# Replacing the shared conditional wait helper with direct semaphore waits and a small predicate on all five engines

A Trainium2 kernel in raw Bass, reviewed for correctness before it was run.

## The reference

~~~python
import numpy as np
import jax
import jax.numpy as jnp
def _softmax(x, axis=-1):
    return jax.nn.softmax(x, axis=axis)
def _gelu(x):
    return jax.nn.gelu(x, approximate=True)
def _silu(x):
    return jax.nn.silu(x)
def _sigmoid(x):
    return jax.nn.sigmoid(x)
def _layernorm(x, axis=-1, eps=1e-05):
    m = jnp.mean(x, axis=axis, keepdims=True)
    v = jnp.var(x, axis=axis, keepdims=True)
    return (x - m) / jnp.sqrt(v + eps)
def _scatter_add(tgt, idx, src, axis=0):
    return tgt.at[idx].add(src)
def _segment_sum(src, seg, n):
    return jax.ops.segment_sum(src, seg, n)
kernel_name = 'mk_adj_resnorm_d1_adj_r2_0d219b'
def setup_inputs(seed: int=0):
    np.random.seed(seed)
    _w = jnp.asarray
    def _rec_inputs():
        import jax
        import jax.numpy as jnp
        _gk = jax.random.key(seed)
        x = -0.000929 + 1 * jax.random.normal(jax.random.fold_in(_gk, 1), (8, 2048, 64), jnp.float32)
        _a = jax.random.bernoulli(jax.random.fold_in(_gk, 2), 0.0078125, (8, 2048, 2048))
        _a = jnp.logical_or(_a, jnp.swapaxes(_a, -1, -2))
        _a = jnp.logical_or(_a, jnp.eye(2048, dtype=bool))
        _af = _a.astype(jnp.float32)
        _af = _af * jax.random.uniform(jax.random.fold_in(_gk, 3), (8, 2048, 2048), jnp.float32, 0.05, 1)
        adj = _af
        return (x, adj)
    x, adj = _rec_inputs()
    def _L0_gnn_setup():
        import jax, jax.numpy as jnp
        import numpy as np
        B, N, C, R = (4, 2048, 64, 16)
        EPS = 1e-12
        key = jax.random.key(seed)
        k_x, k_w, k_u = jax.random.split(key, 3)
        x = jax.random.normal(k_x, (B, N, C), dtype=jnp.float32)
        W = jax.random.uniform(k_w, (B, N, N), dtype=jnp.float32)
        U = 0.01 * jax.random.normal(k_u, (N, R), dtype=jnp.float32)
        w_scale = jnp.asarray(1.0, dtype=jnp.float32)
        return {'x': x, 'W': W, 'U': U, 'w_scale': w_scale}
    _L0_gnn_all = _L0_gnn_setup()
    _L0_gnn_in = {k: v for k, v in _L0_gnn_all.items() if k in ('U', 'w_scale')}
    del _L0_gnn_all
    return {'x': x, 'adj': adj, 'L0_gnn_U': _L0_gnn_in['U'], 'L0_gnn_w_scale': _L0_gnn_in['w_scale']}
def reference(x, adj, L0_gnn_U, L0_gnn_w_scale):
    import jax
    import jax.numpy as jnp
    def _L0_gnn_ref(x, W, U, w_scale):
        import jax, jax.numpy as jnp
        import numpy as np
        B, N, C, R = (4, 2048, 64, 16)
        EPS = 1e-12
        Ws = 0.5 * (W + jnp.swapaxes(W, -1, -2))
        A = jax.nn.sigmoid(U @ U.T)
        K = Ws * A[None, :, :]
        deg = jnp.maximum(K.sum(axis=-1), EPS)
        d = jax.lax.rsqrt(deg)
        K = K * d[:, :, None] * d[:, None, :]
        return w_scale * jnp.einsum('bnm,bmc->bnc', K, x)
    x = _layernorm(x + _L0_gnn_ref(x, adj, L0_gnn_U, L0_gnn_w_scale), axis=-1)
    return x
_drawn_inputs = setup_inputs
def setup_inputs(seed=0):
    import zlib
    import numpy as np
    out = dict(_drawn_inputs(seed))
    spreads = {}
    factors = {'L0_gnn_U': 64.0}
    for name, (base, spread) in spreads.items():
        noise = np.random.default_rng([zlib.crc32(name.encode()), seed]).standard_normal(out[name].shape)
        drawn = base * np.exp(spread * noise) if base else spread * noise
        out[name] = jnp.asarray(drawn.astype(out[name].dtype))
    for name, factor in factors.items():
        out[name] = (out[name] * factor).astype(out[name].dtype)
    return out
~~~

## The kernel before

This version passed the check below.

~~~python
from contextlib import ExitStack
import concourse.bass as bass
from concourse import mybir
F32 = mybir.dt.float32
ALU = mybir.AluOpType
ACT = mybir.ActivationFunctionType
AX = mybir.AxisListType
B, N, C, R = 8, 2048, 64, 16
P = 128
SB = 512
KB = SB // P
NT = N // P
DEG_EPS = 1e-12
LN_EPS = 1e-5
UNITS = [(0, 1), (2, 3), (0, 3), (1, 2), (0, 0), (1, 1), (2, 2), (3, 3), (0, 2), (1, 3)]
DOUBLED = 2
SUPERUNITS = [[(0, 3)], [(1, 2)], [(0, 0), (1, 1)], [(2, 2), (3, 3)], [(0, 2), (1, 3)], [(0, 1)], [(2, 3)]]
W_SLOTS = 4
MIRROR_BANKS = 4
BACK_BANKS = 2
BACK_SLOTS = 4
def first_block(I, J, k):
    return k if I == J else 0
CHUNKS = [(u, I, J, k, P * first_block(I, J, k), SB - P * first_block(I, J, k))
          for u, (I, J) in enumerate(UNITS) for k in range(KB)]
NC = len(CHUNKS)
def places():
    a_at, s_at, at, end = {}, {}, 0, 0
    for u, I, J, k, _, width in CHUNKS:
        a_at[I, J, k] = at
        at += width
        for parity in range(2):
            if parity == 1 and u >= DOUBLED:
                s_at[1, I, J, k] = s_at[0, I, J, k]
            else:
                s_at[parity, I, J, k] = end
                end += width
    return a_at, s_at, at, end
A_AT, S_AT, A_COLS, S_COLS = places()
def loads():
    out = []
    for u, (I, J) in enumerate(UNITS):
        if I != J:
            out.append((J, I, u, True))
        out.append((I, J, u, False))
    return out
LOADS = loads()
NL = len(LOADS)
LOAD_OF = {(row, col): m for m, (row, col, _, _) in enumerate(LOADS)}
assert NL % W_SLOTS == 0 and NC % MIRROR_BANKS == 0
FIRST_UNIT = {J: next((I, K) for I, K in UNITS if K == J) for J in range(N // SB)}
NCOL = sum(not (I == J and k == KB - 1) and not (k == 0 and FIRST_UNIT[J] == (I, J))
           for _, I, J, k, _, _ in CHUNKS) + sum(I == J for J, (I, _) in FIRST_UNIT.items())
def groups():
    out, n, ends = [], 0, {}
    for superunit in SUPERUNITS:
        for k in range(KB):
            natural, back = [], []
            for I, J in superunit:
                natural.append((I, J, k))
                blocks = k if I == J else KB
                if blocks:
                    back.append((I, J, k, blocks, n))
                    n += 1
            out.append((natural, back))
        for unit in superunit:
            ends[unit] = n
    return out, n, ends
GROUPS, NB, UNIT_DONE = groups()
assert NB % BACK_BANKS == 0 and NB % BACK_SLOTS == 0
def ends_of_sums():
    first, last = {}, {}
    for g, (natural, back_products) in enumerate(GROUPS):
        for kind, targets in (("natural", [J for _, J, _ in natural]), ("back", [b[0] for b in back_products])):
            for J in targets:
                first.setdefault(J, (g, kind))
                last[J] = (g, kind)
    return first, last
FIRST, LAST = ends_of_sums()
RESIDUAL_AT, DEGREES_AT, SCALE_AT, VARIANCE_AT, SHIFTS_AT = (1, 4), 2, 3, 26, 28
TURN_Y_AT, SUM_AT = 1, 3
X_LOAD_AT = LOAD_OF[0, 0]
SQUARES_AT, ROOT_AT = 2, 26
def tensor_order(mirrors, products):
    order, c, g, t_mirror, t_group = [], 0, 0, 0.0, 6.1
    while c < (NC if mirrors else 0) or g < (len(GROUPS) if products else 0):
        if g >= len(GROUPS) or not products or (mirrors and c < NC and t_mirror <= t_group):
            order.append(("mirror", c))
            t_mirror += 0.134 + CHUNKS[c][5] * 2.08e-3 + (3.0 if c == 5 else 0.0)
            c += 1
        else:
            order.append(("group", g))
            natural, back = GROUPS[g]
            t_group += sum(1.15 for _ in back) if natural[0][0] != natural[0][1] else 1.3
            g += 1
    return order
def propagate(nc, x, adj, U, w_scale, out):
    with ExitStack() as ctx:
        def sbuf(name, shape):
            return ctx.enter_context(nc.sbuf_tensor(name, shape, F32))
        def psum(name, shape):
            return ctx.enter_context(nc.psum_tensor(name, shape, F32))
        def sem(name):
            return ctx.enter_context(nc.semaphore(name))
        a_store = sbuf("a_store", [P, A_COLS])
        s_store = sbuf("s_store", [P, S_COLS])
        w_ring = sbuf("w_ring", [P, W_SLOTS, KB, SB])
        back = sbuf("back", [P, BACK_SLOTS, SB])
        colacc = sbuf("colacc", [P, N])
        x_in = [sbuf(f"x_in{i}", [P, NT, C]) for i in range(2)]
        x_scaled = sbuf("x_scaled", [P, NT, C])
        y_t = sbuf("y_t", [P, 2, SB])
        res = sbuf("res", [P, NT, C])
        ident = sbuf("ident", [P, P])
        ones = sbuf("ones", [P, 32])
        row_sums = [sbuf(f"row_sums{i}", [P, NT, KB]) for i in range(2)]
        row_sum = sbuf("row_sum", [P, NT])
        deg = sbuf("deg", [P, NT])
        deg_half = sbuf("deg_half", [P, NT])
        deg_inv = sbuf("deg_inv", [P, NT])
        d = sbuf("d", [P, NT])
        d_half = sbuf("d_half", [P, NT])
        d_scale = [sbuf(f"d_scale{i}", [P, NT]) for i in range(2)]
        w_col = sbuf("w_col", [P, 1])
        sums = sbuf("sums", [P, NT])
        neg_mean = sbuf("neg_mean", [P, NT])
        squares = sbuf("squares", [P, NT])
        var = sbuf("var", [P, NT])
        var_inv = sbuf("var_inv", [P, NT])
        rstd = sbuf("rstd", [P, NT])
        shift = sbuf("shift", [P, NT])
        u_in = res[:, :, :].rearrange("p t c -> p (t c)")[:, 0:NT * R]
        u_t = back[0:R, :, :].rearrange("p s c -> p (s c)")
        col_sums = back[:, 0, :]
        y = psum("y", [P, 2, SB])
        mirror = psum("mirror", [P, MIRROR_BANKS, SB])
        turned = psum("turned", [P, BACK_BANKS, SB])
        w_landed = [sem(f"w_landed{i}") for i in range(W_SLOTS)]
        x_landed = [sem(f"x_landed{i}") for i in range(2)]
        u_landed = sem("u_landed")
        scale_landed = sem("scale_landed")
        out_stored = sem("out_stored")
        consts_ready = sem("consts_ready")
        ident_zero = sem("ident_zero")
        rows_clear = sem("rows_clear")
        u_turned = sem("u_turned")
        u_t_ready = sem("u_t_ready")
        a_logits = sem("a_logits")
        a_ready = sem("a_ready")
        mirrored = sem("mirrored")
        summed = sem("summed")
        s_ready = sem("s_ready")
        cols_added = sem("cols_added")
        col_summed = sem("col_summed")
        col_copied = sem("col_copied")
        deg_turned = sem("deg_turned")
        row_summed = sem("row_summed")
        deg_added = sem("deg_added")
        deg_bounded = sem("deg_bounded")
        d_halved = sem("d_halved")
        d_scaled = sem("d_scaled")
        inv_ready = sem("inv_ready")
        d_ready = sem("d_ready")
        x_ready = sem("x_ready")
        s_turned = sem("s_turned")
        back_ready = sem("back_ready")
        back_used = sem("back_used")
        y_copied = sem("y_copied")
        y_turned = sem("y_turned")
        res_ready = sem("res_ready")
        mean_ready = sem("mean_ready")
        squared = sem("squared")
        var_added = sem("var_added")
        var_ready = sem("var_ready")
        rstd_ready = sem("rstd_ready")
        shift_ready = sem("shift_ready")
        normed = sem("normed")
        block = ctx.enter_context(nc.Block())
        def wait(eng, semaphore, value):
            if not isinstance(value, int) or value > 0:
                eng.wait_ge(semaphore, value)
        def col_part(parity, c):
            _, I, J, k, col0, width = CHUNKS[c]
            skip = P if I == J else 0
            if width == skip:
                return None
            at = S_AT[parity, I, J, k]
            return (col0 + skip, width - skip), s_store[:, at + skip:at + width]
        def x_count(p, parity):
            return (p - parity) * 8 + 16
        def lane(J):
            return slice(C * (J % 2), C * (J % 2) + C)
        def all_steps(eng, step):
            step(0, 0)
            step(1, 1)
            with eng.Fori(2, B - 1, 2) as b:
                step(b, 0)
                step(b + 1, 1)
            step(B, B % 2)
            step(B + 1, (B + 1) % 2)
        def has(b, lag):
            return not isinstance(b, int) or 0 <= b - lag < B
        @block.sync
        def _(sp):
            def step(b, parity):
                if not has(b, 0):
                    return
                for m, (row, col, u, _) in enumerate(LOADS):
                    before = (m - W_SLOTS) % NL
                    batch_before = b if m >= W_SLOTS else b - 1
                    if has(batch_before, 0):
                        last_chunk = KB * LOADS[before][2] + KB
                        wait(sp, mirrored if LOADS[before][3] else summed, batch_before * NC + last_chunk)
                    if m == X_LOAD_AT:
                        sp.dma_start(x_in[parity][:, :, :],
                                     x[bass.ds(b, 1), :, :].rearrange("o (t p) c -> p (o t) c", p=P))\
                            .then_inc(x_landed[parity], 16)
                    sp.dma_start(w_ring[:, m % W_SLOTS, :, :],
                                 adj[bass.ds(b, 1), row * SB:(row + 1) * SB, col * SB:(col + 1) * SB]
                                 .rearrange("o (k p) c -> p (o k) c", p=P)).then_inc(w_landed[m % W_SLOTS], 16)
            all_steps(sp, step)
            sp.wait_ge(out_stored, 16 * B)
        @block.gpsimd
        def _(pool):
            pool.memset(ident[:, :], 0.0).then_inc(ident_zero, 1)
            pool.memset(ones[:, :], 1.0).then_inc(consts_ready, 1)
            pool.wait_ge(ident_zero, 1)
            pool.affine_select(out=ident[:, :], in_=ident[:, :], compare_op=ALU.not_equal, fill=1.0, base=0,
                               pattern=[[-1, P]], channel_multiplier=1).then_inc(consts_ready, 1)
            pool.memset(colacc[:, 0:P], 0.0).then_inc(consts_ready, 1)
            def step(b, parity):
                if not has(b, 0):
                    return
                wait(pool, col_summed, b)
                count = 0
                for c, (_, I, J, k, _, _) in enumerate(CHUNKS):
                    part = col_part(parity, c)
                    if part is None or (k == 0 and FIRST_UNIT[J] == (I, J)):
                        continue
                    (first, width), chunk = part
                    acc = colacc[:, J * SB + first:J * SB + SB]
                    wait(pool, s_ready, b * NC + c + 1)
                    if k == 1 and FIRST_UNIT[J] == (I, J):
                        (first0, width0), chunk0 = col_part(parity, c - 1)
                        pool.tensor_tensor(acc, chunk0[:, width0 - width:width0], chunk, ALU.add)\
                            .then_inc(cols_added, 1)
                        if first0 < first:
                            pool.tensor_copy(colacc[:, J * SB + first0:J * SB + first], chunk0[:, 0:width0 - width])\
                                .then_inc(cols_added, 1)
                            count += 1
                    else:
                        wait(pool, cols_added, b * NCOL + count)
                        pool.tensor_tensor(acc, acc, chunk, ALU.add).then_inc(cols_added, 1)
                    count += 1
                assert count == NCOL
            all_steps(pool, step)
        @block.vector
        def _(dve):
            for i in range(2):
                dve.memset(row_sums[i][:, :, :], 0.0).then_inc(rows_clear, 1)
            dve.wait_ge(rows_clear, 2)
            dve.wait_ge(scale_landed, 16)
            def add_mirror(b, c):
                _, I, J, k, col0, width = CHUNKS[c]
                m = LOAD_OF[I, J]
                wait(dve, mirrored, b * NC + c + 1)
                if k == 0:
                    wait(dve, w_landed[m % W_SLOTS], 16 * (b * (NL // W_SLOTS) + m // W_SLOTS + 1))
                bank = mirror[:, c % MIRROR_BANKS, 0:width]
                dve.tensor_tensor(bank, bank, w_ring[:, m % W_SLOTS, k, col0:SB], ALU.add).then_inc(summed, 1)
            def times_a(b, parity, c):
                u, I, J, k, col0, width = CHUNKS[c]
                wait(dve, summed, b * NC + c + 1)
                if isinstance(b, int) and b == 0:
                    dve.wait_ge(a_ready, c + 1)
                if k == 0:
                    if u >= DOUBLED:
                        wait(dve, back_used, (b - 1) * NB + UNIT_DONE[I, J])
                    elif u == 0:
                        wait(dve, back_used, (b - 1) * NB)
                at, a0 = S_AT[parity, I, J, k], A_AT[I, J, k]
                dve.scalar_tensor_tensor(out=s_store[:, at:at + width], in0=mirror[:, c % MIRROR_BANKS, 0:width],
                                         scalar=1.0, in1=a_store[:, a0:a0 + width], op0=ALU.mult, op1=ALU.mult,
                                         accum_out=row_sums[parity][:, KB * I + k, J:J + 1]).then_inc(s_ready, 1)
            def degrees(p, parity):
                wait(dve, s_ready, (p + 1) * NC)
                dve.tensor_reduce(out=row_sum[:, :], in_=row_sums[parity][:, :, :], axis=AX.X, op=ALU.add)\
                    .then_inc(row_summed, 1)
                wait(dve, row_summed, p + 1)
                wait(dve, deg_turned, p + 1)
                by_node = turned[:, 1, :].rearrange("p (k j q) -> p j k q", k=KB, j=KB)[:, :, :, 0]
                dve.tensor_tensor(deg[:, :].rearrange("p (j k) -> p j k", j=KB), by_node,
                                  row_sum[:, :].rearrange("p (j k) -> p j k", j=KB), ALU.add).then_inc(deg_added, 1)
                wait(dve, deg_added, p + 1)
                dve.tensor_scalar(deg_half[:, :], deg[:, :], 0.5, DEG_EPS, ALU.mult, ALU.max).then_inc(deg_bounded, 1)
                wait(dve, deg_bounded, p + 1)
                dve.reciprocal(deg_inv[:, :], deg_half[:, :]).then_inc(inv_ready, 1)
            def scale_x(p, parity):
                wait(dve, d_ready, p + 1)
                dve.tensor_scalar(d_half[:, :], d[:, :], 0.5, None, ALU.mult).then_inc(d_halved, 1)
                dve.tensor_scalar(d_scale[parity][:, :], d[:, :], w_col[:, 0:1], None, ALU.mult).then_inc(d_scaled, 1)
                wait(dve, d_halved, p + 1)
                wait(dve, x_landed[parity], x_count(p, parity))
                wait(dve, back_used, p * NB)
                dve.tensor_tensor(x_scaled[:, :, :], x_in[parity][:, :, :],
                                  d_half[:, :].rearrange("p (t o) -> p t o", o=1).broadcast_to([P, NT, C]), ALU.mult)\
                    .then_inc(x_ready, 1)
            def residual(q, parity, bank):
                wait(dve, y_turned, 2 * q + bank + 1)
                if bank == 0:
                    wait(dve, out_stored, 16 * q)
                    wait(dve, d_scaled, q + 1)
                for lane_ in range(2):
                    for k in range(KB):
                        t = 2 * KB * bank + KB * lane_ + k
                        last = dve.scalar_tensor_tensor(
                            out=res[:, t, :], in0=y[:, bank, P * k + C * lane_:P * k + C * lane_ + C],
                            scalar=d_scale[parity][:, t:t + 1], in1=x_in[parity][:, t, :],
                            op0=ALU.mult, op1=ALU.add, accum_out=sums[:, t:t + 1])
                last.then_inc(res_ready, 1)
            def mean(q):
                wait(dve, res_ready, 2 * q + 2)
                dve.tensor_scalar(neg_mean[:, :], sums[:, :], -1.0 / C, None, ALU.mult).then_inc(mean_ready, 1)
            def variance(q):
                wait(dve, squared, (q + 1) * NT)
                dve.tensor_scalar(var[:, :], squares[:, :], 1.0 / C, LN_EPS, ALU.mult, ALU.add).then_inc(var_added, 1)
                wait(dve, var_added, q + 1)
                dve.reciprocal(var_inv[:, :], var[:, :]).then_inc(var_ready, 1)
            def shifts(q):
                wait(dve, rstd_ready, q + 1)
                dve.tensor_tensor(shift[:, :], neg_mean[:, :], rstd[:, :], ALU.mult).then_inc(shift_ready, 1)
            def step(b, parity):
                p, q = b - 1, b - 2
                if has(b, 0):
                    add_mirror(b, 0)
                for c in range(NC):
                    if has(b, 0):
                        if c + 1 < NC:
                            add_mirror(b, c + 1)
                        times_a(b, parity, c)
                    if c == RESIDUAL_AT[0] and has(b, 2):
                        residual(q, parity, 0)
                    if c == DEGREES_AT and has(b, 1):
                        degrees(p, 1 - parity)
                    if c == RESIDUAL_AT[1] and has(b, 2):
                        residual(q, parity, 1)
                        mean(q)
                    if c == SCALE_AT and has(b, 1):
                        scale_x(p, 1 - parity)
                    if c == VARIANCE_AT and has(b, 2):
                        variance(q)
                    if c == SHIFTS_AT and has(b, 2):
                        shifts(q)
            all_steps(dve, step)
        @block.scalar
        def _(act):
            act.dma_start(u_in, U.rearrange("(p t) r -> p (t r)", p=P)).then_inc(u_landed, 16)
            act.dma_start(w_col[:, :], w_scale.partition_broadcast(P)).then_inc(scale_landed, 16)
            by_tile = u_t.rearrange("r (p t) -> r t p", t=NT)
            act.wait_ge(u_turned, 1)
            act.activation(by_tile[:, 0:NT // 2, :], y[0:R, :, :].rearrange("r s (t p) -> r (s t) p", p=P), ACT.Copy)\
                .then_inc(u_t_ready, 1)
            act.activation(by_tile[:, NT // 2:NT, :], turned[0:R, :, :].rearrange("r s (t p) -> r (s t) p", p=P),
                           ACT.Copy).then_inc(u_t_ready, 1)
            for c, (_, I, J, k, _, width) in enumerate(CHUNKS):
                act.wait_ge(a_logits, c + 1)
                a0 = A_AT[I, J, k]
                act.activation(a_store[:, a0:a0 + width], turned[:, c % BACK_BANKS, 0:width], ACT.Sigmoid)\
                    .then_inc(a_ready, 1)
            def copy_y(q):
                wait(act, y_turned, 2 * q)
                wait(act, squared, NT * q)
                wait(act, back_used, (q + 1) * NB)
                for bank in range(2):
                    act.activation(y_t[:, bank, :], y[:, bank, :], ACT.Copy).then_inc(y_copied, 1)
            def copy_column_sums(p):
                wait(act, col_summed, p + 1)
                act.activation(col_sums, turned[:, 0, :], ACT.Copy).then_inc(col_copied, 1)
            def root_degrees(p):
                wait(act, inv_ready, p + 1)
                act.activation(d[:, :], deg_inv[:, :], ACT.Sqrt).then_inc(d_ready, 1)
            def copy_back(p, n, blocks):
                wait(act, s_turned, p * NB + n + 1)
                if n == 0:
                    wait(act, deg_turned, p + 1)
                wait(act, back_used, p * NB + n + 1 - BACK_SLOTS)
                act.activation(back[:, n % BACK_SLOTS, 0:P * blocks], turned[:, n % BACK_BANKS, 0:P * blocks],
                               ACT.Copy).then_inc(back_ready, 1)
            def square(q, t):
                if t == 0:
                    wait(act, mean_ready, q + 1)
                    wait(act, y_turned, 2 * q + 2)
                junk = y_t[:, t // 8, C * (t % 8):C * (t % 8) + C]
                act.activation(junk, res[:, t, :], ACT.Square, bias=neg_mean[:, t:t + 1],
                               accum_out=squares[:, t:t + 1]).then_inc(squared, 1)
            def root_variance(q):
                wait(act, var_ready, q + 1)
                act.activation(rstd[:, :], var_inv[:, :], ACT.Sqrt).then_inc(rstd_ready, 1)
            def normalise(q, t):
                if t == 0:
                    wait(act, shift_ready, q + 1)
                act.activation(res[:, t, :], res[:, t, :], ACT.Identity, scale=rstd[:, t:t + 1],
                               bias=shift[:, t:t + 1]).then_inc(normed, 1)
                if t == NT - 1:
                    wait(act, normed, (q + 1) * NT)
                    act.dma_start(out[bass.ds(q, 1), :, :].rearrange("o (t p) c -> p (o t) c", p=P), res[:, :, :])\
                        .then_inc(out_stored, 16)
            def step(b, parity):
                p, q = b - 1, b - 2
                if has(b, 2):
                    copy_y(q)
                if has(b, 1):
                    copy_column_sums(p)
                    root_degrees(p)
                for _, back_products in GROUPS:
                    for _, _, _, blocks, n in back_products:
                        if has(b, 1):
                            copy_back(p, n, blocks)
                        if has(b, 2):
                            if SQUARES_AT <= n < SQUARES_AT + NT:
                                square(q, n - SQUARES_AT)
                            if n == ROOT_AT:
                                root_variance(q)
                            if ROOT_AT < n <= ROOT_AT + NT // 2:
                                normalise(q, 2 * (n - ROOT_AT - 1))
                                normalise(q, 2 * (n - ROOT_AT - 1) + 1)
            all_steps(act, step)
        @block.tensor
        def _(pe):
            pe.wait_ge(consts_ready, 3)
            pe.wait_ge(u_landed, 16)
            for t in range(NT):
                bank = y if t < NT // 2 else turned
                last = pe.transpose(bank[0:R, t // KB % 2, P * (t % KB):P * (t % KB) + P], u_in[:, R * t:R * t + R],
                                    ident[:, :])
            last.then_inc(u_turned, 1)
            pe.wait_ge(u_t_ready, 2)
            def logits(c):
                _, I, J, k, col0, width = CHUNKS[c]
                if c >= BACK_BANKS:
                    pe.wait_ge(a_ready, c + 1 - BACK_BANKS)
                row = I * SB + k * P
                pe.matmul(turned[:, c % BACK_BANKS, 0:width], u_t[:, row:row + P],
                          u_t[:, J * SB + col0:J * SB + SB], start=True, stop=True).then_inc(a_logits, 1)
            def turn_mirror(b, c):
                _, I, J, k, col0, _ = CHUNKS[c]
                m = LOAD_OF[J, I]
                if k == 0:
                    wait(pe, w_landed[m % W_SLOTS], 16 * (b * (NL // W_SLOTS) + m // W_SLOTS + 1))
                wait(pe, s_ready, b * NC + c + 1 - MIRROR_BANKS)
                for j in range(col0 // P, KB):
                    last = pe.transpose(mirror[:, c % MIRROR_BANKS, P * j - col0:P * j - col0 + P],
                                        w_ring[:, m % W_SLOTS, j, P * k:P * k + P], ident[:, :])
                last.then_inc(mirrored, 1)
            def sum_columns(p):
                wait(pe, cols_added, (p + 1) * NCOL)
                wait(pe, s_ready, (p + 1) * NC)
                wait(pe, back_ready, p * NB)
                if isinstance(p, int) and p == 0:
                    pe.wait_ge(a_ready, NC)
                for J in range(KB):
                    last = pe.matmul(turned[32 * J:32 * J + 32, 0, :], ones[:, :], colacc[:, J * SB:J * SB + SB],
                                     start=True, stop=True)
                last.then_inc(col_summed, 1)
            def turn_column_sums(p):
                wait(pe, col_copied, p + 1)
                for k in range(KB):
                    last = pe.transpose(turned[:, 1, P * k:P * k + P], col_sums[:, P * k:P * k + P], ident[:, :])
                last.then_inc(deg_turned, 1)
            def turn_y(q, bank):
                wait(pe, y_copied, 2 * q + bank + 1)
                for k in range(KB):
                    last = pe.transpose(y[:, bank, P * k:P * k + P], y_t[:, bank, P * k:P * k + P], ident[:, :])
                last.then_inc(y_turned, 1)
            def turn_back(p, parity, I, J, k, blocks, n):
                wait(pe, back_ready, p * NB + n + 1 - BACK_BANKS)
                for i in range(blocks):
                    at = S_AT[parity, I, J, i] + P * (k - first_block(I, J, i))
                    last = pe.transpose(turned[:, n % BACK_BANKS, P * i:P * i + P], s_store[:, at:at + P], ident[:, :])
                last.then_inc(s_turned, 1)
            def group_turns(p, parity, g):
                for I, J, k, blocks, n in GROUPS[g][1]:
                    turn_back(p, parity, I, J, k, blocks, n)
            def group_products(p, parity, g):
                natural, back_products = GROUPS[g]
                for I, J, k in natural:
                    at, block0 = S_AT[parity, I, J, k], first_block(I, J, k)
                    pe.matmul(y[lane(J), J // 2, P * block0:SB], x_scaled[:, KB * I + k, :],
                              s_store[:, at:at + SB - P * block0], start=FIRST[J] == (g, "natural"),
                              stop=LAST[J] == (g, "natural"))
                for I, J, k, blocks, n in back_products:
                    wait(pe, back_ready, p * NB + n + 1)
                    pe.matmul(y[lane(I), I // 2, 0:P * blocks], x_scaled[:, KB * J + k, :],
                              back[:, n % BACK_SLOTS, 0:P * blocks], start=FIRST[I] == (g, "back"),
                              stop=LAST[I] == (g, "back")).then_inc(back_used, 1)
            def step(b, parity):
                p, q = b - 1, b - 2
                group = 0
                if has(b, 0) and not has(b, 1):
                    logits(0)
                    logits(1)
                for kind, n in tensor_order(has(b, 0), has(b, 1)):
                    if kind == "mirror":
                        if not has(b, 1) and n + 2 < NC:
                            logits(n + 2)
                        turn_mirror(b, n)
                    if has(b, 2) and (kind, n) == (("mirror", TURN_Y_AT) if has(b, 0) else ("group", 0)):
                        turn_y(q, 0)
                        turn_y(q, 1)
                    if has(b, 1) and (kind, n) == (("mirror", SUM_AT) if has(b, 0) else ("group", 0)):
                        sum_columns(p)
                        turn_column_sums(p)
                    if kind == "group":
                        if n == 0:
                            wait(pe, x_ready, p + 1)
                            wait(pe, res_ready, 2 * p)
                            group_turns(p, 1 - parity, 0)
                        if n + 1 < len(GROUPS):
                            group_turns(p, 1 - parity, n + 1)
                        group_products(p, 1 - parity, n)
                if has(b, 2) and not has(b, 1):
                    turn_y(q, 0)
                    turn_y(q, 1)
            all_steps(pe, step)
_INS = ["x", "adj", "L0_gnn_U", "L0_gnn_w_scale"]
def kernel(**inputs):
    import numpy as _np
    import concourse.bacc as _bacc
    from concourse import mybir as _mybir
    from concourse.bass_utils import run_bass_kernel_spmd as _run
    nc = _bacc.Bacc("TRN2", target_bir_lowering=False, num_devices=1, dynamic_dma_scratch_size=1024)
    arrays, args = {}, []
    for name in _INS:
        a = _np.ascontiguousarray(inputs[name])
        if a.ndim == 0:
            a = a.reshape(1)
        arrays[f"in_{name}_dram"] = a
        args.append(nc.dram_tensor(f"in_{name}_dram", a.shape, _mybir.dt.from_np(a.dtype), kind="ExternalInput").ap())
    out = nc.dram_tensor("out_0_dram", (B, N, C), _mybir.dt.float32, kind="ExternalOutput").ap()
    propagate(nc, *args, out)
    r = _run(nc, [arrays], core_ids=[0])
    return r.results[0]["out_0_dram"]
~~~

## The change

Most of the kernel's semaphore waits went through one helper that dropped a wait when its count was a Python integer of zero or less. This version writes each wait as a direct `wait_ge` on its engine, so the semaphore and the count can be read at the point of use. Waits whose count can reach zero or below in the first batches are guarded by `due(...)`, which makes the same test. The pool engine's running counter is renamed `done`, so that `count` can hold the value being waited on.

~~~diff
--- before.py
+++ after.py
@@ -175,11 +175,10 @@
         rstd_ready = sem("rstd_ready")
         shift_ready = sem("shift_ready")
         normed = sem("normed")
         block = ctx.enter_context(nc.Block())
-        def wait(eng, semaphore, value):
-            if not isinstance(value, int) or value > 0:
-                eng.wait_ge(semaphore, value)
+        def due(count):
+            return not isinstance(count, int) or count > 0
         def col_part(parity, c):
             _, I, J, k, col0, width = CHUNKS[c]
             skip = P if I == J else 0
             if width == skip:
@@ -209,9 +208,12 @@
                     before = (m - W_SLOTS) % NL
                     batch_before = b if m >= W_SLOTS else b - 1
                     if has(batch_before, 0):
                         last_chunk = KB * LOADS[before][2] + KB
-                        wait(sp, mirrored if LOADS[before][3] else summed, batch_before * NC + last_chunk)
+                        if LOADS[before][3]:
+                            sp.wait_ge(mirrored, batch_before * NC + last_chunk)
+                        else:
+                            sp.wait_ge(summed, batch_before * NC + last_chunk)
                     if m == X_LOAD_AT:
                         sp.dma_start(x_in[parity][:, :, :],
                                      x[bass.ds(b, 1), :, :].rearrange("o (t p) c -> p (o t) c", p=P))\
                             .then_inc(x_landed[parity], 16)
@@ -230,30 +232,32 @@
             pool.memset(colacc[:, 0:P], 0.0).then_inc(consts_ready, 1)
             def step(b, parity):
                 if not has(b, 0):
                     return
-                wait(pool, col_summed, b)
-                count = 0
+                if due(count := b):
+                    pool.wait_ge(col_summed, count)
+                done = 0
                 for c, (_, I, J, k, _, _) in enumerate(CHUNKS):
                     part = col_part(parity, c)
                     if part is None or (k == 0 and FIRST_UNIT[J] == (I, J)):
                         continue
                     (first, width), chunk = part
                     acc = colacc[:, J * SB + first:J * SB + SB]
-                    wait(pool, s_ready, b * NC + c + 1)
+                    pool.wait_ge(s_ready, b * NC + c + 1)
                     if k == 1 and FIRST_UNIT[J] == (I, J):
                         (first0, width0), chunk0 = col_part(parity, c - 1)
                         pool.tensor_tensor(acc, chunk0[:, width0 - width:width0], chunk, ALU.add)\
                             .then_inc(cols_added, 1)
                         if first0 < first:
                             pool.tensor_copy(colacc[:, J * SB + first0:J * SB + first], chunk0[:, 0:width0 - width])\
                                 .then_inc(cols_added, 1)
-                            count += 1
+                            done += 1
                     else:
-                        wait(pool, cols_added, b * NCOL + count)
+                        if due(count := b * NCOL + done):
+                            pool.wait_ge(cols_added, count)
                         pool.tensor_tensor(acc, acc, chunk, ALU.add).then_inc(cols_added, 1)
-                    count += 1
-                assert count == NCOL
+                    done += 1
+                assert done == NCOL
             all_steps(pool, step)
         @block.vector
         def _(dve):
             for i in range(2):
@@ -262,55 +266,59 @@
             dve.wait_ge(scale_landed, 16)
             def add_mirror(b, c):
                 _, I, J, k, col0, width = CHUNKS[c]
                 m = LOAD_OF[I, J]
-                wait(dve, mirrored, b * NC + c + 1)
+                dve.wait_ge(mirrored, b * NC + c + 1)
                 if k == 0:
-                    wait(dve, w_landed[m % W_SLOTS], 16 * (b * (NL // W_SLOTS) + m // W_SLOTS + 1))
+                    dve.wait_ge(w_landed[m % W_SLOTS], 16 * (b * (NL // W_SLOTS) + m // W_SLOTS + 1))
                 bank = mirror[:, c % MIRROR_BANKS, 0:width]
                 dve.tensor_tensor(bank, bank, w_ring[:, m % W_SLOTS, k, col0:SB], ALU.add).then_inc(summed, 1)
             def times_a(b, parity, c):
                 u, I, J, k, col0, width = CHUNKS[c]
-                wait(dve, summed, b * NC + c + 1)
+                dve.wait_ge(summed, b * NC + c + 1)
                 if isinstance(b, int) and b == 0:
                     dve.wait_ge(a_ready, c + 1)
                 if k == 0:
                     if u >= DOUBLED:
-                        wait(dve, back_used, (b - 1) * NB + UNIT_DONE[I, J])
+                        if due(count := (b - 1) * NB + UNIT_DONE[I, J]):
+                            dve.wait_ge(back_used, count)
                     elif u == 0:
-                        wait(dve, back_used, (b - 1) * NB)
+                        if due(count := (b - 1) * NB):
+                            dve.wait_ge(back_used, count)
                 at, a0 = S_AT[parity, I, J, k], A_AT[I, J, k]
                 dve.scalar_tensor_tensor(out=s_store[:, at:at + width], in0=mirror[:, c % MIRROR_BANKS, 0:width],
                                          scalar=1.0, in1=a_store[:, a0:a0 + width], op0=ALU.mult, op1=ALU.mult,
                                          accum_out=row_sums[parity][:, KB * I + k, J:J + 1]).then_inc(s_ready, 1)
             def degrees(p, parity):
-                wait(dve, s_ready, (p + 1) * NC)
+                dve.wait_ge(s_ready, (p + 1) * NC)
                 dve.tensor_reduce(out=row_sum[:, :], in_=row_sums[parity][:, :, :], axis=AX.X, op=ALU.add)\
                     .then_inc(row_summed, 1)
-                wait(dve, row_summed, p + 1)
-                wait(dve, deg_turned, p + 1)
+                dve.wait_ge(row_summed, p + 1)
+                dve.wait_ge(deg_turned, p + 1)
                 by_node = turned[:, 1, :].rearrange("p (k j q) -> p j k q", k=KB, j=KB)[:, :, :, 0]
                 dve.tensor_tensor(deg[:, :].rearrange("p (j k) -> p j k", j=KB), by_node,
                                   row_sum[:, :].rearrange("p (j k) -> p j k", j=KB), ALU.add).then_inc(deg_added, 1)
-                wait(dve, deg_added, p + 1)
+                dve.wait_ge(deg_added, p + 1)
                 dve.tensor_scalar(deg_half[:, :], deg[:, :], 0.5, DEG_EPS, ALU.mult, ALU.max).then_inc(deg_bounded, 1)
-                wait(dve, deg_bounded, p + 1)
+                dve.wait_ge(deg_bounded, p + 1)
                 dve.reciprocal(deg_inv[:, :], deg_half[:, :]).then_inc(inv_ready, 1)
             def scale_x(p, parity):
-                wait(dve, d_ready, p + 1)
+                dve.wait_ge(d_ready, p + 1)
                 dve.tensor_scalar(d_half[:, :], d[:, :], 0.5, None, ALU.mult).then_inc(d_halved, 1)
                 dve.tensor_scalar(d_scale[parity][:, :], d[:, :], w_col[:, 0:1], None, ALU.mult).then_inc(d_scaled, 1)
-                wait(dve, d_halved, p + 1)
-                wait(dve, x_landed[parity], x_count(p, parity))
-                wait(dve, back_used, p * NB)
+                dve.wait_ge(d_halved, p + 1)
+                dve.wait_ge(x_landed[parity], x_count(p, parity))
+                if due(count := p * NB):
+                    dve.wait_ge(back_used, count)
                 dve.tensor_tensor(x_scaled[:, :, :], x_in[parity][:, :, :],
                                   d_half[:, :].rearrange("p (t o) -> p t o", o=1).broadcast_to([P, NT, C]), ALU.mult)\
                     .then_inc(x_ready, 1)
             def residual(q, parity, bank):
-                wait(dve, y_turned, 2 * q + bank + 1)
+                dve.wait_ge(y_turned, 2 * q + bank + 1)
                 if bank == 0:
-                    wait(dve, out_stored, 16 * q)
-                    wait(dve, d_scaled, q + 1)
+                    if due(count := 16 * q):
+                        dve.wait_ge(out_stored, count)
+                    dve.wait_ge(d_scaled, q + 1)
                 for lane_ in range(2):
                     for k in range(KB):
                         t = 2 * KB * bank + KB * lane_ + k
                         last = dve.scalar_tensor_tensor(
@@ -318,17 +326,17 @@
                             scalar=d_scale[parity][:, t:t + 1], in1=x_in[parity][:, t, :],
                             op0=ALU.mult, op1=ALU.add, accum_out=sums[:, t:t + 1])
                 last.then_inc(res_ready, 1)
             def mean(q):
-                wait(dve, res_ready, 2 * q + 2)
+                dve.wait_ge(res_ready, 2 * q + 2)
                 dve.tensor_scalar(neg_mean[:, :], sums[:, :], -1.0 / C, None, ALU.mult).then_inc(mean_ready, 1)
             def variance(q):
-                wait(dve, squared, (q + 1) * NT)
+                dve.wait_ge(squared, (q + 1) * NT)
                 dve.tensor_scalar(var[:, :], squares[:, :], 1.0 / C, LN_EPS, ALU.mult, ALU.add).then_inc(var_added, 1)
-                wait(dve, var_added, q + 1)
+                dve.wait_ge(var_added, q + 1)
                 dve.reciprocal(var_inv[:, :], var[:, :]).then_inc(var_ready, 1)
             def shifts(q):
-                wait(dve, rstd_ready, q + 1)
+                dve.wait_ge(rstd_ready, q + 1)
                 dve.tensor_tensor(shift[:, :], neg_mean[:, :], rstd[:, :], ALU.mult).then_inc(shift_ready, 1)
             def step(b, parity):
                 p, q = b - 1, b - 2
                 if has(b, 0):
@@ -367,43 +375,46 @@
                 a0 = A_AT[I, J, k]
                 act.activation(a_store[:, a0:a0 + width], turned[:, c % BACK_BANKS, 0:width], ACT.Sigmoid)\
                     .then_inc(a_ready, 1)
             def copy_y(q):
-                wait(act, y_turned, 2 * q)
-                wait(act, squared, NT * q)
-                wait(act, back_used, (q + 1) * NB)
+                if due(count := 2 * q):
+                    act.wait_ge(y_turned, count)
+                if due(count := NT * q):
+                    act.wait_ge(squared, count)
+                act.wait_ge(back_used, (q + 1) * NB)
                 for bank in range(2):
                     act.activation(y_t[:, bank, :], y[:, bank, :], ACT.Copy).then_inc(y_copied, 1)
             def copy_column_sums(p):
-                wait(act, col_summed, p + 1)
+                act.wait_ge(col_summed, p + 1)
                 act.activation(col_sums, turned[:, 0, :], ACT.Copy).then_inc(col_copied, 1)
             def root_degrees(p):
-                wait(act, inv_ready, p + 1)
+                act.wait_ge(inv_ready, p + 1)
                 act.activation(d[:, :], deg_inv[:, :], ACT.Sqrt).then_inc(d_ready, 1)
             def copy_back(p, n, blocks):
-                wait(act, s_turned, p * NB + n + 1)
+                act.wait_ge(s_turned, p * NB + n + 1)
                 if n == 0:
-                    wait(act, deg_turned, p + 1)
-                wait(act, back_used, p * NB + n + 1 - BACK_SLOTS)
+                    act.wait_ge(deg_turned, p + 1)
+                if due(count := p * NB + n + 1 - BACK_SLOTS):
+                    act.wait_ge(back_used, count)
                 act.activation(back[:, n % BACK_SLOTS, 0:P * blocks], turned[:, n % BACK_BANKS, 0:P * blocks],
                                ACT.Copy).then_inc(back_ready, 1)
             def square(q, t):
                 if t == 0:
-                    wait(act, mean_ready, q + 1)
-                    wait(act, y_turned, 2 * q + 2)
+                    act.wait_ge(mean_ready, q + 1)
+                    act.wait_ge(y_turned, 2 * q + 2)
                 junk = y_t[:, t // 8, C * (t % 8):C * (t % 8) + C]
                 act.activation(junk, res[:, t, :], ACT.Square, bias=neg_mean[:, t:t + 1],
                                accum_out=squares[:, t:t + 1]).then_inc(squared, 1)
             def root_variance(q):
-                wait(act, var_ready, q + 1)
+                act.wait_ge(var_ready, q + 1)
                 act.activation(rstd[:, :], var_inv[:, :], ACT.Sqrt).then_inc(rstd_ready, 1)
             def normalise(q, t):
                 if t == 0:
-                    wait(act, shift_ready, q + 1)
+                    act.wait_ge(shift_ready, q + 1)
                 act.activation(res[:, t, :], res[:, t, :], ACT.Identity, scale=rstd[:, t:t + 1],
                                bias=shift[:, t:t + 1]).then_inc(normed, 1)
                 if t == NT - 1:
-                    wait(act, normed, (q + 1) * NT)
+                    act.wait_ge(normed, (q + 1) * NT)
                     act.dma_start(out[bass.ds(q, 1), :, :].rearrange("o (t p) c -> p (o t) c", p=P), res[:, :, :])\
                         .then_inc(out_stored, 16)
             def step(b, parity):
                 p, q = b - 1, b - 2
@@ -445,36 +456,39 @@
             def turn_mirror(b, c):
                 _, I, J, k, col0, _ = CHUNKS[c]
                 m = LOAD_OF[J, I]
                 if k == 0:
-                    wait(pe, w_landed[m % W_SLOTS], 16 * (b * (NL // W_SLOTS) + m // W_SLOTS + 1))
-                wait(pe, s_ready, b * NC + c + 1 - MIRROR_BANKS)
+                    pe.wait_ge(w_landed[m % W_SLOTS], 16 * (b * (NL // W_SLOTS) + m // W_SLOTS + 1))
+                if due(count := b * NC + c + 1 - MIRROR_BANKS):
+                    pe.wait_ge(s_ready, count)
                 for j in range(col0 // P, KB):
                     last = pe.transpose(mirror[:, c % MIRROR_BANKS, P * j - col0:P * j - col0 + P],
                                         w_ring[:, m % W_SLOTS, j, P * k:P * k + P], ident[:, :])
                 last.then_inc(mirrored, 1)
             def sum_columns(p):
-                wait(pe, cols_added, (p + 1) * NCOL)
-                wait(pe, s_ready, (p + 1) * NC)
-                wait(pe, back_ready, p * NB)
+                pe.wait_ge(cols_added, (p + 1) * NCOL)
+                pe.wait_ge(s_ready, (p + 1) * NC)
+                if due(count := p * NB):
+                    pe.wait_ge(back_ready, count)
                 if isinstance(p, int) and p == 0:
                     pe.wait_ge(a_ready, NC)
                 for J in range(KB):
                     last = pe.matmul(turned[32 * J:32 * J + 32, 0, :], ones[:, :], colacc[:, J * SB:J * SB + SB],
                                      start=True, stop=True)
                 last.then_inc(col_summed, 1)
             def turn_column_sums(p):
-                wait(pe, col_copied, p + 1)
+                pe.wait_ge(col_copied, p + 1)
                 for k in range(KB):
                     last = pe.transpose(turned[:, 1, P * k:P * k + P], col_sums[:, P * k:P * k + P], ident[:, :])
                 last.then_inc(deg_turned, 1)
             def turn_y(q, bank):
-                wait(pe, y_copied, 2 * q + bank + 1)
+                pe.wait_ge(y_copied, 2 * q + bank + 1)
                 for k in range(KB):
                     last = pe.transpose(y[:, bank, P * k:P * k + P], y_t[:, bank, P * k:P * k + P], ident[:, :])
                 last.then_inc(y_turned, 1)
             def turn_back(p, parity, I, J, k, blocks, n):
-                wait(pe, back_ready, p * NB + n + 1 - BACK_BANKS)
+                if due(count := p * NB + n + 1 - BACK_BANKS):
+                    pe.wait_ge(back_ready, count)
                 for i in range(blocks):
                     at = S_AT[parity, I, J, i] + P * (k - first_block(I, J, i))
                     last = pe.transpose(turned[:, n % BACK_BANKS, P * i:P * i + P], s_store[:, at:at + P], ident[:, :])
                 last.then_inc(s_turned, 1)
@@ -488,9 +502,9 @@
                     pe.matmul(y[lane(J), J // 2, P * block0:SB], x_scaled[:, KB * I + k, :],
                               s_store[:, at:at + SB - P * block0], start=FIRST[J] == (g, "natural"),
                               stop=LAST[J] == (g, "natural"))
                 for I, J, k, blocks, n in back_products:
-                    wait(pe, back_ready, p * NB + n + 1)
+                    pe.wait_ge(back_ready, p * NB + n + 1)
                     pe.matmul(y[lane(I), I // 2, 0:P * blocks], x_scaled[:, KB * J + k, :],
                               back[:, n % BACK_SLOTS, 0:P * blocks], start=FIRST[I] == (g, "back"),
                               stop=LAST[I] == (g, "back")).then_inc(back_used, 1)
             def step(b, parity):
@@ -511,10 +525,11 @@
                         sum_columns(p)
                         turn_column_sums(p)
                     if kind == "group":
                         if n == 0:
-                            wait(pe, x_ready, p + 1)
-                            wait(pe, res_ready, 2 * p)
+                            pe.wait_ge(x_ready, p + 1)
+                            if due(count := 2 * p):
+                                pe.wait_ge(res_ready, count)
                             group_turns(p, 1 - parity, 0)
                         if n + 1 < len(GROUPS):
                             group_turns(p, 1 - parity, n + 1)
                         group_products(p, 1 - parity, n)
~~~

## The check

The check is the build for the chip, then a run in the instruction-level simulator with its race detector on. The run must end, and the outputs must be finite and agree with the reference within bounds. The ways it can end:

A. it passes
B. a data race: two accesses to the same memory (SBUF, PSUM or DRAM) that nothing orders, a PSUM bank conflict among them
C. a semaphore race: a wait that different increments can meet, or an increment or clear that is not ordered with a wait and can change what the wait sees
D. deadlock or hang: instructions wait on each other for ever, whether the build finds the cycle, the simulator stops, or the run times out
E. NaN or inf turns up in an output or on the way
F. wrong values: finite, but they differ from the reference by more than the check allows
G. a read of memory that was never written or still holds another tile's data, or an access out of bounds
H. the build refuses the kernel: no space, an operand or instruction that the hardware rules do not allow, or a check of the builder such as low-precision accumulation
I. the chip stops the program with an error

## The review, before the run

The change should leave each engine's instruction stream as it was. The old helper emitted `wait_ge` unless the value was an integer ≤ 0. The new `due` is the same test, `not isinstance(count, int) or count > 0`. The faults to look for are a lost wait, a wait with the wrong semaphore or count, an unguarded count that can be ≤ 0, a guard on the wrong expression, or a name clash.

Constants: 10 units give NC = 40. NL = 16, so NL // W_SLOTS = 4. NB = 4+4+6+6+8+4+4 = 36. NCOL = 40−8+1 = 33.

**Waits that lost the guard**
- SP: `batch_before * NC + last_chunk` sits under `has(batch_before, 0)`, and `last_chunk` is at least 4. Splitting the conditional keeps `mirrored` for the transposed loads and `summed` for the others.
- Pool: `s_ready` at `b * NC + c + 1` is at least 1.
- DVE: `mirrored`, `summed` and `w_landed` are at least 1, 1 and 16. Counts in `p + 1` or `q + 1` are called only under `has(b, 1)` or `has(b, 2)`, so p, q ≥ 0. `x_count(p, parity)` gives 16 at p=0 (parity 0) and at p=1 (parity 1).
- ACT: `(q + 1) * NB` ≥ 36, `p * NB + n + 1` ≥ 1, `2 * q + 2` ≥ 2.
- PE: `(p + 1) * NCOL`, `(p + 1) * NC`, `2 * q + bank + 1` and `p * NB + n + 1` are all positive.

**Waits that kept a guard**
- `times_a`: at b=0 the doubled-slot count is −36, and the others are −36 + UNIT_DONE, at most −8. All are skipped as before. At b=1, u=0 gives 0 and is skipped; units with `u >= DOUBLED` wait on 14, 20 or 28, or on 4 and 8 for (0,3) and (1,2).
- `turn_mirror`: `b * NC + c + 1 - MIRROR_BANKS` skips only c ≤ 3 of batch 0, when the four banks are fresh.
- `turn_back` skips n ≤ 1 at p=0, and `copy_back` skips n ≤ 3, matching BACK_BANKS = 2 and BACK_SLOTS = 4.
- `scale_x`, `sum_columns`, the first group on PE and the pool's `col_summed` skip only at p or b = 0; `copy_y` and `residual` skip nothing, since b is symbolic at q = 0.

**Loop trips.** `Fori(2, B - 1, 2)` runs 2, 4, 6, with b or b + 1 symbolic. `due` returns True for an expression, as the helper did, and the same expression object reaches `wait_ge`. Steps 8 and 9 use integers.

**Names.** The pool step is the place deserving least trust, because `count` used to be the counter. The assignment in `if due(count := b * NCOL + done)` now overwrites `count`. The total lives in `done`, which is incremented after the extra `tensor_copy` and at the loop's end. Unit (0,1) skips k=0, k=1 makes `done` 1, and k=2 waits on 1. The assertion still reaches 33. Elsewhere `count` is a local used at once. `due(count := ...)` is legal Python, and no closure reads another function's `count`.

**Leftover calls.** Walking every helper on SP, Pool, DVE, ACT and PE finds no remaining `wait(...)`, so no NameError. Unchanged code such as `logits` already called `pe.wait_ge`.

**Buffers.** Every `then_inc`, access pattern, matmul flag, DMA and order of issue is untouched. The `w_ring` slots remain ordered by `mirrored`/`summed`; mirror banks by `s_ready`; `turned` and `back` by `back_ready`/`back_used`; `y` by `y_turned`, `back_used` and `res_ready`. `res` remains ordered by `out_stored` and `normed`. The first-touch conditions and all arithmetic are unchanged, so uninitialised reads and numerics match the version that passed.

Chances: A 96%, B 1%, C 0.5%, D 0.8%, E 0.2%, F 0.5%, G 0.2%, H 0.6%, I 0.2%.

Forecast: A

## The result

The version passed the check.

## Why

The change is a rewrite of how waits are spelled, and both versions passed the same check. The old helper emitted a wait when `not isinstance(value, int) or value > 0`. The new predicate is `return not isinstance(count, int) or count > 0`. Three things had to hold: the same waits, with the same counts, on the same semaphores.

**Dropped guards.** These are safe because the counts cannot reach zero.
- `dve.wait_ge(mirrored, b * NC + c + 1)` is at least 1.
- Counts in `p + 1` are reached only under `has(b, 1)`, and counts in `q + 1` only under `has(b, 2)`. So p and q are never negative.
- On the sync engine the wait sits under `has(batch_before, 0)`, and `last_chunk` is at least 4.

**Kept guards.** These cover every count that can be zero or negative, and one that cannot, the pool's count on `cols_added`.
- In batch 0, `(b - 1) * NB + UNIT_DONE[I, J]` reaches at most -36 + 28 = -8.
- In batch 0, `b * NC + c + 1 - MIRROR_BANKS` is positive from c = 4, the first reuse of a mirror bank.
- At p = 0, `p * NB + n + 1 - BACK_SLOTS` is positive from n = 4, where `copy_back` first returns to a slot it has already written.

A guard with a wrong constant could drop a wait at a reuse and leave two accesses unordered. An unguarded negative count would be a new kind of wait, and what the builder does with one is not shown (not run).

**Loop trips.** `eng.Fori(2, B - 1, 2)` gives b = 2, 4, 6 with symbolic values. Such a count is not an int, so both versions always emit the wait. At b = 2, `2 * q` is zero when the code runs, and the wait is still emitted. This was so before the change too.

**The name `count` on the pool engine.** It used to be the running total, and `count := b * NCOL + done` now assigns it. The total moved to `done`, which is stepped in both places, and `assert done == NCOL` closes it at 33.

Had the total kept the name, batch 0 would have hidden the slip, because `0 * 33 + count` leaves it alone. In batch 1 the first such wait would rightly ask for 34. Adding one gives 35, and the next would ask for 33 + 35 = 68 instead of 35. The assertion would then have stopped the build (not run).

**The split conditional.** `if LOADS[before][3]:` keeps `mirrored` for loads that are only turned, and `summed` for the rest. If swapped, a natural load's `w_ring` slot could be overwritten once its chunk was `mirrored`, while the vector engine still had to read it in `add_mirror` (not run).

**Leftover calls.** No `wait(` call survives in the five blocks. One would have raised a NameError while the kernel was being built.

The pass does not settle whether every guard is needed. The pool's guard on `cols_added` never skips anything: the first wait to reach it already has `done` at 1. The emitted streams of the two versions are not shown side by side, so their equality rests on reading the code.

## On a chip

No run on a chip is shown. The Trainium skill's VectorE page reports that on trn2 a result can be read stale by the next instruction of the same engine when no semaphore stands between them. From the code, the waits for such chains, `dve.wait_ge(row_summed, p + 1)` for one, are all still there, but whether they suffice under real timing is open.

## The review in hindsight

The forecast was right. The deciding step was to treat the change as an equivalence and sort the waits into guard dropped or guard kept, with the smallest count worked out for most of them. Naming the pool step as least trusted was also sound, since that is the one place where a name changed its meaning.

One line is thin. The review says `turn_back` "skips n ≤ 1 at p=0" as "matching BACK_BANKS", and gives `turned` as ordered by `back_ready`/`back_used`. Those two banks are not fresh at that point, because the column sums have just used them. The first turns are ordered by `pe.wait_ge(col_copied, p + 1)` for bank 0, and by `pe.wait_ge(x_ready, p + 1)` for bank 1, which `degrees` reads earlier on the vector engine. Those lines keep their counts through the change, so the conclusion stands.

## What to carry to other kernels

When a conditional wait helper is replaced by direct calls, compute the smallest value of every count, and check that the guard remains wherever that value can be zero or negative. Treat symbolic loop values separately from Python integers, because the test may pass all of them. When a new assignment reuses the name of a running counter, trace the second batch as well as the first, since a factor of zero can hide the damage in batch 0.
